# A change to a kernel

A Trainium2 kernel in raw Bass. Each change is traced through the code before it is run; then its result is given, and at the end why.

## The inputs

The reference program's inputs, by name, type and shape:

~~~text
L0_attn_x: float32 [2, 1024, 128]
L0_attn_w_q: float32 [128, 128]
L0_attn_b_q: float32 [128]
L0_attn_w_k: float32 [128, 128]
L0_attn_b_k: float32 [128]
L0_attn_w_v: float32 [128, 128]
L0_attn_b_v: float32 [128]
L0_attn_w_out: float32 [128, 128]
L0_attn_b_out: float32 [128]
L0_ffn_Wr: float32 [48, 128]
L0_ffn_W1: float32 [48, 4, 128, 128]
L0_ffn_b1: float32 [48, 4, 128]
L0_ffn_W2: float32 [48, 4, 128, 32]
L0_ffn_b2: float32 [48, 4, 32]
L1_attn_Wq: float32 [128, 128]
L1_attn_bq: float32 [128]
L1_attn_Wkd: float32 [128, 64]
L1_attn_bkd: float32 [64]
L1_attn_Wku: float32 [32, 256]
L1_attn_bku: float32 [256]
L1_attn_Wo: float32 [128, 128]
L1_attn_bo: float32 [128]
L1_ffn_centroids: float32 [8, 128]
L1_ffn_ln_g: float32 [8, 128]
L1_ffn_ln_b: float32 [8, 128]
L1_ffn_w1: float32 [8, 128, 512]
L1_ffn_b1: float32 [8, 512]
L1_ffn_w2: float32 [8, 512, 128]
L1_ffn_b2: float32 [8, 128]
~~~

## The kernel

This version passes the check below. Parts that the changes do not touch are left out, as marked.

~~~python
import concourse.bass as bass
from concourse import mybir
from contextlib import ExitStack
def build(nc, a, out):
    fp32 = mybir.dt.float32
    bf16 = mybir.dt.bfloat16
    u32 = mybir.dt.uint32
    ALU = mybir.AluOpType
    ACT = mybir.ActivationFunctionType
    AX = mybir.AxisListType
    x_dram, wr_dram = a["L0_attn_x"], a["L0_ffn_Wr"]
    B, S, D = x_dram.shape
    P = 128
    T = B * S
    NT = T // P
    BT = S // P
# ... lines 17 to 21 left out
    EPS = 1e-5
    SC0 = float(D) ** -0.5
    NC = T // 512
    H1, DH = 16, 8
    SC1 = float(DH) ** -0.5
    E1, _, F1 = a["L1_ffn_w1"].shape
    FC = F1 // P
    LAT = a["L1_attn_Wku"].shape[0]
    GH = 4
    NG = B * H1 // GH
# ... lines 32 to 35 left out
    STEPS = []
# ... lines 37 to 39 left out
            STEPS.append((qc, kt, q0, (qc + 1) * 512 - q0))
    NSTEP = len(STEPS)
    UNITS = []
    for u in range(8):
# ... lines 44 to 51 stand in the diff
            return ctx.enter_context(nc.sbuf_tensor(name, shape, dt))
        def pb(name, shape, dt=fp32):
            return ctx.enter_context(nc.psum_tensor(name, shape, dt))
        def sem(name):
            return ctx.enter_context(nc.semaphore(name))
        xn_rows = nc.dram_tensor("xn_rows", [T, D], fp32, kind="Internal").ap()
        NACC = 4
        acc_rows = nc.dram_tensor("acc_rows", [NACC * T, D], fp32, kind="Internal").ap()
        q_scr = nc.dram_tensor("q_scr", [B, 3, NG // B, DH, GH * S], bf16, kind="Internal").ap()
        k_scr = nc.dram_tensor("k_scr", [B, 3, NG // B, DH, GH * S], bf16, kind="Internal").ap()
        m_scr = nc.dram_tensor("m_scr", [NG, 3 * GH * BT, P], bf16, kind="Internal").ap()
# ... lines 63 to 65 left out
        x_sb = sb("x_sb", [P, NT, D])
        xn = sb("xn", [P, NT, D])
        xnT = sb("xnT", [P, T])
        qk_mem = sb("qk_mem", [P, 2, T])
        qT, kT = qk_mem[:, 0, :], qk_mem[:, 1, :]
        v_sb = sb("v_sb", [P, NT, D])
        s_sb = sb("s_sb", [P, NT, D])
        stats = sb("stats", [P, NT, 6])
        mv = sb("mv", [P, NT, 2])
        rstd = sb("rstd", [P, NT])
        var_e = sb("var_e", [P, NT])
        sdev = sb("sdev", [P, NT])
# ... lines 78 to 106 left out
        nbias = sb("nbias", [P, NT])
# ... lines 108 to 126 left out
        before = sb("before", [P, P], bf16)
        onesb = sb("onesb", [P, P], bf16)
        wq1 = sb("wq1", [P, P])
        wkd = sb("wkd", [P, 2 * LAT])
        wku = sb("wku", [LAT, 2 * P])
# ... lines 132 to 136 left out
        bcol1 = sb("bcol1", [P, 2])
# ... lines 138 to 140 left out
        cenT = sb("cenT", [P, E1])
# ... lines 142 to 147 left out
        latA = hb[0:LAT, :, :].rearrange("p a n -> p (a n)")
        latB = hg[0:LAT, :, :].rearrange("p a n -> p (a n)")
        latT = w1r_flat[0:LAT, NACC * T:NACC * T + T]
        parts_mem = w2s_flat.bitcast(bf16)
        parts = [parts_mem[:, 3 * T * i:3 * T * i + 3 * T].rearrange("p (a t) -> p a t", a=3) for i in range(2)]
# ... lines 153 to 174 left out
        aff, cand, onehot, full = [rt_mem[:, i * NT * E1:(i + 1) * NT * E1] for i in range(4)]
        aff, cand, onehot = [v.rearrange("p (t e) -> p t e", e=E1) for v in (aff, cand, onehot)]
        full = full.rearrange("p (e t) -> p e t", e=E1)
        rank = rt_mem[:, 4 * NT * E1:6 * NT * E1].rearrange("p (a t e) -> p a t e", a=2, e=E1)
# ... lines 179 to 182 left out
        onehotb = sb("onehotb", [P, NT, E1], bf16)
# ... lines 184 to 192 left out
        pS = pb("pS", [P, 2, S])
        pT = pb("pT", [P, 2, 512])
        pM = pb("pM", [P, 512])
        pH = pb("pH", [P, 512])
        names = ("s_const s_xrows s_zero s_ones "
                 "s_st s_mv s_ve s_sd s_rstd s_xn s_wload s_wrload s_bload s_b1load s_b2load s_w2load "
                 "s_wtr s_wt s_xtr s_xt s_lg s_lgc s_pj s_pje_a s_pje_v "
                 "s_S s_max s_nm s_exp s_tr s_ev s_pv s_oT s_op s_ri s_fin "
                 "s_t1 s_t2 s_t3 s_tf s_hb s_sl s_we s_wn s_ctr s_cc s_so "
                 "s_k1 s_w1load s_b1load1 s_cload s_wall s_xs0 s_silu s_x1 s_af s_rt s_oh s_rk s_rkc "
# ... lines 203 to 209 stand in the diff
        s_g = [sem(f"s_gat{i}") for i in range(4)]
        s_w1 = [sem(f"s_w1_{i}") for i in range(RING)]
        s_sc = [sem(f"s_sc{i}") for i in range(2)]
# ... lines 213 to 222 left out
        def ffn_part(n):
            m = n - FFN0
# ... lines 225 to 240 left out
        def _(sp):
# ... lines 242 to 308 left out
            def load_stack(g):
# ... lines 310 to 317 left out
                for x in range(3):
                    for y in range(3):
                        r = 24 * x + 8 * y
                        for side in range(2):
                            src = (q_scr[b, x, g4], k_scr[b, y, g4])[side]
# ... lines 323 to 370 left out
        def _(pool):
# ... lines 372 to 416 left out
            def build_v(g):
# ... lines 418 to 420 left out
                src = v_sb[:, b * BT:b * BT + BT, g4 * GH * DH:(g4 + 1) * GH * DH].rearrange("p t (j d) -> p t j d", d=DH)
                pool.tensor_copy(v_ext[:, g % 2, :, :, 0:DH], src).then_inc(sm["s_ve_b"], 1)
            pool.wait_ge(sm["s_x1"], 8)
            for g in range(3):
                pool.memset(stack(1, g)[64:KM, :, :], 1.0).then_inc(sm["s_vo"], 1)
            pool.wait_ge(sm["s_v1e"], NC)
            pool.wait_ge(sm["s_vv"], NC)
            pool.wait_ge(sm["s_vo"], 3)
            pool.memset(xnT[:, :], 0.0).then_inc(sm["s_vz"], 1)
            pool.wait_ge(sm["s_vz"], 1)
            pool.memset(v_ext[:, :, :, :, DH:DH + 1], 1.0).then_inc(sm["s_vz"], 1)
# ... lines 432 to 434 left out
            pool.wait_ge(sm["s_xn"], 3 * NT)
            pool.wait_ge(sm["s_xs0"], 32)
            for t in range(NT):
                pool.indirect_dma_start(out=xs_rows, out_offset=bass.IndirectOffsetOnAxis(ap=pos[:, t:t + 1], axis=0),
                                        in_=s_sb[:, t, :], in_offset=None).then_inc(sm["s_pos"], 16)
            for n in range(NG * NSTEP + 2):
                if n < NG * NSTEP:
                    qc, kt, q0, cols = STEPS[n % NSTEP]
# ... lines 443 to 447 left out
                if n % NSTEP == NSTEP - 3 and 2 <= n // NSTEP + 1 < NG:
                    build_v(n // NSTEP + 1)
                m = n - (FFN0 + 3 * NSORT + 1)
# ... lines 451 to 457 stand in the diff
        def _(pe):
            pe.wait_ge(sm["s_const"], 3)
            pe.wait_ge(sm["s_wload"], 64)
            for j in range(4):
                last = nc.tensor.transpose(pT[:, 0, j * P:j * P + P], w_in[:, j, :], ident[:, :])
# ... lines 463 to 465 left out
            nc.tensor.transpose(pM[:, 0:E0], wr_in[:, :], ident[0:E0, 0:E0])
            for j in range(2):
                last = nc.tensor.transpose(pM[:, 64 + 96 * j:160 + 96 * j], b1_in[:, j, :], ident[0:96, 0:96])
            pe.wait_ge(sm["s_cload"], 64)
            nc.tensor.transpose(pM[:, 256:256 + E1], cen_in[:, :], ident[0:E1, 0:E1])
            last = nc.tensor.transpose(pM[:, 272:272 + 6 * E1], small_in[:, :], ident[0:6 * E1, 0:6 * E1])
            last.then_inc(sm["s_wtr"], 1)
            for c in range(NC):
                pe.wait_ge(sm["s_xn"], 4 * c + 4)
# ... lines 475 to 488 left out
            dst = [pS[:, 1, 0:512], pS[:, 1, 512:1024], pM[:, :], pH[:, :]]
# ... lines 490 to 594 left out
                if p:
                    down(p - 1)
            down(NP - 1)
            pe.wait_ge(sm["s_perm"], 3)
# ... lines 599 to 605 stand in the diff
                        pe.wait_ge(sm["s_lae"], 4)
# ... lines 607 to 612 stand in the diff
                        pe.wait_ge(sm["s_q1e"], c - 1)
                    nc.tensor.matmul(pS[:, 0, (c % 2) * 512:(c % 2) * 512 + 512], wqp[:, :],
                                     xnT[:, c * 512:c * 512 + 512], start=True, stop=True).then_inc(sm["s_q1"], 1)
                for c in (2 * b, 2 * b + 1):
                    if c % 2:
                        pe.wait_ge(sm["s_lae"], 2 * c)
                    for h in range(2):
                        last = nc.tensor.matmul(pT[0:LAT, h, :], wkd[:, h * LAT:h * LAT + LAT],
                                                xnT[:, c * 512:c * 512 + 512], start=True, stop=True)
                    last.then_inc(sm["s_la"], 1)
                for c in (2 * b, 2 * b + 1):
                    if b:
                        pe.wait_ge(sm["s_kke"], c - 1)
# ... lines 626 to 650 stand in the diff
                if u % NU == 0:
# ... lines 652 to 657 stand in the diff
                if heads == 2:
                    spans = [(j, 0, 0, keys), (j + 1, 512, 0, keys)]
                else:
                    spans = [(j, 0, 0, 512), (j, 512, 512, keys - 512)]
                for h, at, k0, w in spans:
                    diag = heads == 2 or k0
                    last = nc.tensor.matmul(pS[:, u % 2, at:at + w], stack(0, g)[0:KQ, h, qt * P:qt * P + P],
                                            stack(1, g)[0:KQ, h, k0:k0 + w], start=True, stop=not diag)
                    if diag:
                        last = nc.tensor.matmul(pS[:, u % 2, at + w - P:at + w], identb[:, :], causal[:, :],
                                                start=False, stop=True)
                last.then_inc(sm["s_u"], 1)
            def turn_m(g):
                pe.wait_ge(sm["s_msp"], 5 * g + 5)
                nc.tensor.transpose(pH[:, :].bitcast(bf16)[0:3 * GH * BT, 0:P],
                                    mparts[:, :, :, :].rearrange("p a j t -> p (a j t)"), identb[:, :]).then_inc(sm["s_mt"], 1)
            def score(n, j):
                e = GH * n + j
                g = n // NSTEP
                qc, kt, q0, cols = STEPS[n % NSTEP]
                if n % NSTEP == 0 and j == 0:
                    pe.wait_ge(sm["s_mrow"], 16 * (g + 1))
                if e >= 2:
                    pe.wait_ge(sm["s_e1"], e - 1)
                nc.tensor.matmul(pT[:, j % 2, 0:cols], stack(1, g)[0:KM, j, kt * P:kt * P + P],
                                 stack(0, g)[0:KM, j, q0:q0 + cols], start=True, stop=True).then_inc(sm["s_s1"], 1)
# ... lines 684 to 703 left out
            def ffn(j, sub):
                if sub == 0:
# ... lines 706 to 708 left out
                    nc.tensor.transpose(pH[:, 0:P], xs_in[:, j % 4, :], ident[:, :]).then_inc(sm["s_fa"], 1)
# ... lines 710 to 722 left out
            def turn_heads(c):
                pe.wait_ge(sm["s_nrm"], NG * (c // 2 + 1))
                if c:
                    pe.wait_ge(sm["s_fin1"], c)
                for t in range(4):
                    last = nc.tensor.transpose(pH[:, t * P:t * P + P], o_sb[:, 4 * c + t, :], ident[:, :])
                last.then_inc(sm["s_ot"], 1)
            def project1(c):
                pe.wait_ge(sm["s_ote"], c + 1)
                for t in range(4):
                    last = nc.tensor.matmul(pH[:, t * P:t * P + P], hs[:, c % 2, t * P:t * P + P], wo1[:, :],
                                            start=True, stop=True)
# ... lines 735 to 755 stand in the diff
                    if ffn_count(n):
                        wait_ffn(pe, ffn_count(n))
                    turn_m((n + 4) // NSTEP)
                j, sub = ffn_part(n)
                if sub >= 0:
                    pe.wait_ge(sm["s_mte"], 1 + (n + 4) // NSTEP if (n + 4) // NSTEP < NG else NG)
                    ffn(j, sub)
                for c in range(NC // 2):
                    if n == OUT0 + 4 * c:
                        if c == 0:
                            pe.wait_ge(sm["s_fce"], NSORT)
                        turn_heads(c)
                    if n == OUT0 + 4 * c + 1:
                        project1(c)
                if not last_step:
                    score(n, 3)
                if 1 <= n <= NG * NSTEP:
                    weigh(n - 1)
            for c in range(NC // 2, NC):
                turn_heads(c)
# ... lines 776 to 789 stand in the diff
                nc.vector.tensor_tensor(nw_, rs_, rs_, ALU.mult).then_inc(sm["s_rstd"], 1)
                dve.wait_ge(sm["s_rstd"], 5 * k + 2)
                nc.vector.tensor_tensor(nw_, nw_, ve_, ALU.mult).then_inc(sm["s_rstd"], 1)
                dve.wait_ge(sm["s_rstd"], 5 * k + 3)
                nc.vector.tensor_scalar(nw_, nw_, -0.5, 1.5, ALU.mult, ALU.add).then_inc(sm["s_rstd"], 1)
# ... lines 795 to 800 stand in the diff
            def route_a(dve):
                dve.wait_ge(sm["s_rt"], 1)
                nc.vector.tensor_reduce(amax[:, :], aff[:, :, :], AX.X, ALU.max).then_inc(sm["s_rt"], 1)
                dve.wait_ge(sm["s_rt"], 2)
                wide = amax[:, :].unsqueeze(2).to_broadcast([P, NT, E1])
                nc.vector.tensor_tensor(cand[:, :, :], aff[:, :, :], wide, ALU.is_equal).then_inc(sm["s_rt"], 1)
                dve.wait_ge(sm["s_rt"], 3)
                dve.wait_ge(sm["s_k1"], 10)
                em = em8[:, :].unsqueeze(1).to_broadcast([P, NT, E1])
                nc.vector.tensor_tensor(cand[:, :, :], cand[:, :, :], em, ALU.mult).then_inc(sm["s_rt"], 1)
                dve.wait_ge(sm["s_rt"], 4)
                nc.vector.tensor_reduce(emin[:, :], cand[:, :, :], AX.X, ALU.min).then_inc(sm["s_rt"], 1)
                dve.wait_ge(sm["s_rt"], 5)
                em_w = emin[:, :].unsqueeze(2).to_broadcast([P, NT, E1])
                nc.vector.tensor_tensor(onehot[:, :, :], em, em_w, ALU.is_equal).then_inc(sm["s_oh"], 1)
                nc.vector.tensor_tensor(onehotb[:, :, :], em, em_w, ALU.is_equal).then_inc(sm["s_oh"], 1)
                nc.vector.tensor_copy(smallW[:, :, 0:FC], smallT[:, 0:FC * E1].rearrange("p (e c) -> p e c", c=FC)).then_inc(sm["s_smw"], 1)
                nc.vector.tensor_copy(smallW[:, :, FC], smallT[:, FC * E1:(FC + 1) * E1]).then_inc(sm["s_smw"], 1)
                nc.vector.tensor_copy(smallW[:, :, FC + 1], smallT[:, (FC + 1) * E1:(FC + 2) * E1]).then_inc(sm["s_smw"], 1)
            def route_b(dve):
                n = 5
                def step(ins):
                    nonlocal n
                    n += 1
                    ins.then_inc(sm["s_rt"], 1)
                    dve.wait_ge(sm["s_rt"], n)
                dve.wait_ge(sm["s_rkc"], 1)
                src = rank[:, 1, :, :]
                for k in range(4):
                    sh, dst = 1 << k, cum[:, k % 2, :, :]
                    step(nc.vector.tensor_copy(dst[:, 0:sh, :], src[:, 0:sh, :]))
                    step(nc.vector.tensor_tensor(dst[:, sh:NT, :], src[:, sh:NT, :], src[:, 0:NT - sh, :], ALU.add))
                    src = dst
                count = src[:, NT - 1, :].unsqueeze(2).to_broadcast([P, E1, NT])
                step(nc.vector.tensor_tensor(full[:, :, :], count, m128[:, :].unsqueeze(1).to_broadcast([P, E1, NT]), ALU.is_gt))
                step(nc.vector.tensor_reduce(ctile[:, 0, :], full[:, :, :], AX.X, ALU.add))
                step(nc.vector.tensor_copy(ctile[:, 1, :], ctile[:, 0, :]))
                for e in range(1, E1):
                    step(nc.vector.tensor_tensor(ctile[:, 1, e:e + 1], ctile[:, 1, e:e + 1], ctile[:, 1, e - 1:e], ALU.add))
                step(nc.vector.tensor_tensor(ctile[:, 2, :], ctile[:, 1, :], ctile[:, 0, :], ALU.subtract))
                base = ctile[:, 2, :].unsqueeze(1).to_broadcast([P, NT, E1])
                step(nc.vector.tensor_tensor(cand[:, :, :], src, rank[:, 1, :, :], ALU.subtract))
                step(nc.vector.scalar_tensor_tensor(cand[:, :, :], base, float(P), cand[:, :, :], ALU.mult, ALU.add))
                nc.vector.tensor_tensor(tile_c[:, :, :], ctile[:, 1, :].unsqueeze(1).to_broadcast([P, NSORT, E1]),
                                        iota_j[:, :].unsqueeze(2).to_broadcast([P, NSORT, E1]), ALU.is_le).then_inc(sm["s_te"], 1)
                dve.wait_ge(sm["s_te"], 1)
                nc.vector.tensor_reduce(tile_f[:, :], tile_c[:, :, :], AX.X, ALU.add).then_inc(sm["s_te"], 1)
                dve.wait_ge(sm["s_te"], 2)
                nc.vector.tensor_scalar(tile_e[:, :], tile_f[:, :], float(E1 - 1), None, ALU.min).then_inc(sm["s_te"], 1)
                dve.wait_ge(sm["s_te"], 3)
                nc.vector.tensor_tensor(cand[:, :, :], cand[:, :, :], rank[:, 0, :, :], ALU.add).then_inc(sm["s_te"], 1)
                dve.wait_ge(sm["s_te"], 4)
                nc.vector.tensor_tensor(cand[:, :, :], cand[:, :, :], onehot[:, :, :], ALU.mult).then_inc(sm["s_te"], 1)
                dve.wait_ge(sm["s_te"], 5)
                nc.vector.tensor_reduce(pos_f[:, :], cand[:, :, :], AX.X, ALU.add).then_inc(sm["s_te"], 1)
                dve.wait_ge(sm["s_te"], 6)
                nc.vector.tensor_copy(pos[:, :], pos_f[:, :]).then_inc(sm["s_te"], 1)
# ... lines 858 to 861 left out
                for c in range(2):
                    nc.vector.memset(so[64 * h:64 * h + 64, :, c], float(T * (2 * c + h))).then_inc(sm["s_ones"], 1)
            for c in range(4):
# ... lines 865 to 871 stand in the diff
            dst = [pS[:, 1, 0:512], pS[:, 1, 512:1024], pM[:, :], pH[:, :]]
            for c in range(NC):
                dve.wait_ge(sm["s_pj"], 3 * c + 3)
                nc.vector.tensor_tensor(v_sb[:, 4 * c:4 * c + 4, :],
                                        dst[(3 * c + 2) % 4].rearrange("p (t d) -> p t d", d=D),
                                        bvo[:, 0:1, :].to_broadcast([P, 4, D]), ALU.add).then_inc(sm["s_pje_v"], 1)
            dve.wait_ge(sm["s_w1load"], 64)
            dve.wait_ge(sm["s_b1load1"], 96)
            for dst_, src_ in ((brow_p, brow_qk[:, :]), (wqp, wq1[:, :]), (wkp, wku[:, 0:P])):
                nc.vector.tensor_copy(dst_[:, :].rearrange("p (g d j) -> p g d j", d=DH, j=GH),
                                      src_.rearrange("p (g j d) -> p g d j", d=DH, j=GH)).then_inc(sm["s_perm"], 1)
            def finish(i):
# ... lines 884 to 890 left out
                nc.vector.scalar_tensor_tensor(s_sb[:, i, :], pH[:, 0:P], rinv[:, i:i + 1], bvo[:, 1, :],
                                               ALU.mult, ALU.add).then_inc(sm["s_fin"], 1)
            def rowmax(i):
                dve.wait_ge(sm["s_S"], i + 1)
                nc.vector.tensor_reduce(nmax[:, i:i + 1], pS[:, i % 2, :], AX.X, ALU.max, negate=True).then_inc(sm["s_max"], 1)
                dve.wait_ge(sm["s_max"], i + 1)
                nc.vector.tensor_scalar(nbias[:, i:i + 1], nmax[:, i:i + 1], SC0, None, ALU.mult).then_inc(sm["s_nm"], 1)
# ... lines 898 to 930 left out
            def columns():
                dve.wait_ge(sm["s_ctr"], 1)
                for h in range(2):
                    part = slice(64 * h, 64 * h + 64)
                    for k, dst_ in ((0, w_col), (1, i_col)):
                        src = pM[part, 256 + E0 * k:256 + E0 * k + E0].rearrange("p (n two) -> p n two", two=2)
# ... lines 937 to 953 left out
            def lift(p):
# ... lines 955 to 957 left out
                nc.vector.tensor_copy(xgT[:, p % 2, :], pT[:, p % 2, 0:P]).then_inc(sm["s_xge"], 1)
            def scale_y(p):
# ... lines 960 to 962 left out
                nc.vector.tensor_scalar(y_sb[:, p % 4, :], (pM, pH)[p % 2][:, 0:D], w_col[:, p:p + 1], None,
                                        ALU.mult).then_inc(sm["s_ysc"], 1)
            lift(0)
            for p in range(NP):
# ... lines 967 to 969 left out
                nc.vector.tensor_tensor(hb[:, p % 2, :].rearrange("p (n c) -> p n c", c=64),
                                        pS[:, p % 2, 0:512].rearrange("p (n c) -> p n c", c=64),
                                        b1T[:, 8 * p:8 * p + 8].unsqueeze(2).to_broadcast([P, 8, 64]),
                                        ALU.add).then_inc(sm["s_hbias"], 1)
                if p + 1 < NP:
                    lift(p + 1)
                if p:
# ... lines 977 to 983 stand in the diff
                    nc.vector.tensor_tensor(accs[:, 0:2, t4, :], accs[:, 0:2, t4, :], accs[:, 2:4, t4, :], ALU.add).then_inc(sm["s_sum"], 1)
                    dve.wait_ge(sm["s_sum"], 2 * c + 1)
                    nc.vector.tensor_tensor(accs[:, 0, t4, :], accs[:, 0, t4, :], accs[:, 1, t4, :], ALU.add).then_inc(sm["s_sum"], 1)
                for c in (2 * b, 2 * b + 1):
                    t4 = slice(4 * c, 4 * c + 4)
                    dve.wait_ge(sm["s_silu"], c + 1)
                    nc.vector.tensor_tensor(s_sb[:, t4, :], s_sb[:, t4, :], accs[:, 1, t4, :], ALU.mult).then_inc(sm["s_x1"], 1)
                    dve.wait_ge(sm["s_x1"], 2 * c + 1)
                    nc.vector.tensor_tensor(x_sb[:, t4, :], x_sb[:, t4, :], s_sb[:, t4, :], ALU.add).then_inc(sm["s_x1"], 1)
# ... lines 993 to 1026 stand in the diff
                dve.wait_ge(sm["s_u"], u + 1)
                if u % NU == 0 and g:
                    dve.wait_ge(sm["s_msp"], 5 * g)
                keys = (qt + 1) * P
                if heads == 2:
                    nc.vector.tensor_reduce(negm[:, j:j + 2, qt],
                                            pS[:, u % 2, :].rearrange("p (a k) -> p a k", a=2)[:, :, 0:keys],
                                            AX.X, ALU.max, negate=True).then_inc(sm["s_um"], 1)
                else:
                    nc.vector.tensor_reduce(negm[:, j, qt:qt + 1], pS[:, u % 2, 0:keys],
                                            AX.X, ALU.max, negate=True).then_inc(sm["s_um"], 1)
                if u % NU == NU - 1:
                    split_m(g)
            def split_m(g):
                dve.wait_ge(sm["s_um"], NU * (g + 1))
                if g:
                    dve.wait_ge(sm["s_mt"], g)
                nc.vector.tensor_copy(mparts[:, 0, :, :], negm[:, :, :]).then_inc(sm["s_msp"], 1)
                dve.wait_ge(sm["s_msp"], 5 * g + 1)
                nc.vector.tensor_tensor(negr[:, :, :], negm[:, :, :], mparts[:, 0, :, :], ALU.subtract).then_inc(sm["s_msp"], 1)
                dve.wait_ge(sm["s_msp"], 5 * g + 2)
                nc.vector.tensor_copy(mparts[:, 1, :, :], negr[:, :, :]).then_inc(sm["s_msp"], 1)
                dve.wait_ge(sm["s_msp"], 5 * g + 3)
                nc.vector.tensor_tensor(negr[:, :, :], negr[:, :, :], mparts[:, 1, :, :], ALU.subtract).then_inc(sm["s_msp"], 1)
                dve.wait_ge(sm["s_msp"], 5 * g + 4)
                nc.vector.tensor_copy(mparts[:, 2, :, :], negr[:, :, :]).then_inc(sm["s_msp"], 1)
            def rows_m(g):
                dve.wait_ge(sm["s_mt"], g + 1)
                if g:
                    dve.wait_ge(sm["s_mscr"], 16 * g)
                nc.vector.tensor_copy(mrows[:, :], pH[:, :].bitcast(bf16)[0:3 * GH * BT, 0:P]).then_inc(sm["s_mte"], 1)
# ... lines 1058 to 1072 left out
            def add_bias(c):
                dve.wait_ge(sm["s_pj1"], c + 1)
                if c == 0:
                    dve.wait_ge(sm["s_fc"], NSORT)
                nc.vector.tensor_tensor(s_fin[:, 4 * c:4 * c + 4, :], pH[:, :].rearrange("p (t d) -> p t d", d=D),
                                        brow1[:, 1:2, :].to_broadcast([P, 4, D]), ALU.add).then_inc(sm["s_fin1"], 1)
            def weigh_experts():
                dve.wait_ge(sm["s_al"], 1)
                nc.vector.tensor_scalar(alpha[:, 1, :], alpha[:, 0, :], 1.0, None, ALU.add).then_inc(sm["s_als"], 1)
# ... lines 1082 to 1085 left out
                for t in range(NT):
                    nc.vector.scalar_tensor_tensor(f_sb[:, t, :], f_sb[:, t, :], alpha[:, 2, t:t + 1], xn[:, t, :],
                                                   ALU.mult, ALU.add).then_inc(sm["s_als"], 1)
            def normalise(r):
                g, qc = r // 2, r % 2
                b, g4 = g // (NG // B), g % (NG // B)
                dve.wait_ge(sm["s_tr1"], r + 1)
                acc = pM[:, :].rearrange("p (t j c) -> p t j c", t=4, j=GH)
                nc.vector.reciprocal(rden[:, :, :], acc[:, :, :, DH]).then_inc(sm["s_rd1"], 1)
                dve.wait_ge(sm["s_rd1"], r + 1)
                t0 = b * BT + 4 * qc
                o = o_sb[:, t0:t0 + 4, g4 * GH * DH:(g4 + 1) * GH * DH].rearrange("p t (j d) -> p t j d", d=DH)
                nc.vector.tensor_tensor(o, acc[:, :, :, 0:DH], rden[:, :, :].unsqueeze(3).to_broadcast([P, 4, GH, DH]),
# ... lines 1099 to 1115 stand in the diff
                    fetch_w(0)
                if n == FFN0 - 1:
                    fetch_w(1)
# ... lines 1119 to 1121 left out
                if sub == 1:
# ... lines 1123 to 1125 left out
                    nc.vector.tensor_tensor(hs[:, j % 2, :].rearrange("p (c t) -> p c t", c=FC),
                                            pH[:, :].rearrange("p (c t) -> p c t", c=FC),
                                            s_tile[:, j % 2, 0:FC].unsqueeze(2).to_broadcast([P, FC, P]),
                                            ALU.add).then_inc(sm["s_fbe"], 1)
                if sub == 2:
# ... lines 1131 to 1133 left out
                    nc.vector.tensor_tensor(ys_sb[:, j % 2, :], pH[:, 0:D], b2_tile[:, j % 2, :],
                                            ALU.add).then_inc(sm["s_fce"], 1)
# ... lines 1136 to 1145 left out
                nc.vector.tensor_tensor(s_fin[:, t4, :], s_fin[:, t4, :], f_sb[:, t4, :], ALU.mult).then_inc(sm["s_fin2"], 1)
                dve.wait_ge(sm["s_fin2"], 2 * c + 1)
                nc.vector.tensor_tensor(x_sb[:, t4, :], x_sb[:, t4, :], s_fin[:, t4, :], ALU.add).then_inc(sm["s_fin2"], 1)
        @block.scalar
        def _(act):
# ... lines 1151 to 1165 left out
            dst = [pS[:, 1, 0:512], pS[:, 1, 512:1024], pM[:, :], pH[:, :]]
            for c in range(NC):
                for j in range(2):
                    n = 3 * c + j
                    act.wait_ge(sm["s_pj"], n + 1)
                    nc.scalar.activation((qT, kT)[j][:, c * 512:c * 512 + 512], dst[n % 4], ACT.Identity,
                                         bias=bqk[:, j:j + 1]).then_inc(sm["s_pje_a"], 1)
# ... lines 1173 to 1178 left out
            def move_out(i):
# ... lines 1180 to 1182 left out
                nc.scalar.copy(oT[:, :], pM[:, 0:P]).then_inc(sm["s_oT"], 1)
            for i in range(NT):
# ... lines 1185 to 1187 left out
                for h in range(2):
# ... lines 1189 to 1191 left out
                    nc.scalar.copy(probsT[:, i % 2, h * 512:h * 512 + 512], pT[:, h, :]).then_inc(sm["s_ev"], 1)
                if i == CAP // 8 + 1:
                    act.wait_ge(sm["s_wn"], 1)
                    nc.scalar.activation(slot_m[:, :], slot_v[:, :], ACT.Exp, bias=slot_s[:, 0:1],
                                         accum_out=slot_s[:, 1:2]).then_inc(sm["s_we"], 1)
            move_out(NT - 1)
            for p in range(NP):
                act.wait_ge(sm["s_hbias"], p + 1)
# ... lines 1200 to 1225 stand in the diff
                        act.wait_ge(sm["s_lat"], c - 1)
# ... lines 1227 to 1246 stand in the diff
                qc, kt, q0, cols = STEPS[n % NSTEP]
                act.wait_ge(sm["s_s1"], GH * n + j + 1)
                if n >= 2:
                    act.wait_ge(sm["s_pv1"], n - 1)
                nc.scalar.activation(pr1[:, n % 2, j, 0:cols], pT[:, j % 2, 0:cols], ACT.Exp, scale=SC1).then_inc(sm["s_e1"], 1)
            def move_heads(c):
                act.wait_ge(sm["s_ot"], c + 1)
                nc.scalar.copy(hs[:, c % 2, :], pH[:, :]).then_inc(sm["s_ote"], 1)
            for n in range(NG * NSTEP + 2):
                if n < NG * NSTEP:
# ... lines 1257 to 1264 left out
                if sub == 0:
# ... lines 1266 to 1269 left out
                    nc.scalar.activation(xlT[:, :], pH[:, 0:P], ACT.Identity, bias=s_tile[:, j % 2, FC + 1:FC + 2],
                                         scale=s_tile[:, j % 2, FC:FC + 1]).then_inc(sm["s_fae"], 1)
# ... lines 1272 to 1306 left out
~~~

## The check

Each version is built for the chip and then run in the instruction-level simulator with its race detector on. The run must end, and the outputs must be finite and agree with the reference within bounds. A version can fail by a data race, a semaphore race, a deadlock, NaN or inf, wrong values, a read of memory that it has not written, or a refusal by the build. The simulator fills memory that was never written with NaN and refuses most reads of bytes that still belong to an earlier tile.

## Change 1, to the kernel above

~~~diff
--- before.py
+++ after.py
@@ -44,8 +44,10 @@
         UNITS += [(u // 2, 1, 4 + 2 * (u % 2)), (u // 2, 1, 5 + 2 * (u % 2)), (2 * (u // 4), 2, u % 4)]
     NU = len(UNITS)
     AHEAD = NU + 8
-    FFN0 = NSTEP
+    FFN0 = 8
     OUT0 = FFN0 + 3 * NSORT + 1
+    def units_before(n):
+        return min(NG * NU, NU + 2 + 3 * n, AHEAD + 2 * n)
     ctx = ExitStack()
     with ctx:
         def sb(name, shape, dt=fp32):
@@ -203,7 +205,7 @@
                  "s_q1 s_q1e s_la s_lae s_lat s_kk s_kke s_vv s_v1e s_cp s_sub s_scr "
                  "s_u s_um s_msp s_mt s_mte s_mrow s_s1 s_e1 s_sel s_pv1 s_ace s_tr1 s_rd1 s_nrm s_ve_b "
                  "s_pos s_te s_wj s_fa s_fae s_fb s_fbe s_relu s_fc s_fce s_al s_als s_g1 s_gate "
-                 "s_fin2 s_perm s_btr s_bte s_mscr s_ot s_ote s_pj1 s_fin1 s_vz s_vo s_smw "
+                 "s_fin2 s_perm s_btr s_bte s_mscr s_ot s_ote s_pj1 s_fin1 s_vz s_vo s_smw s_lnb "
                  "s_xgt s_xge s_h s_hbias s_gelu s_y s_ysc s_accz s_sum s_out").split()
         sm = {n: sem(n) for n in names}
         s_x = [sem(f"s_xin{c}") for c in range(4)]
@@ -451,7 +453,7 @@
                 if m == 0:
                     for i in range(2):
                         pool.wait_ge(s_ysd[i], 16 * ((NSORT + 1 - i) // 2))
-                for t in range(2 * m, 2 * m + 2) if 0 <= m < NT // 2 else ():
+                for t in (m,) if 0 <= m < NT else ():
                     pool.indirect_dma_start(out=f_sb[:, t, :], out_offset=None, in_=ys_rows,
                                             in_offset=bass.IndirectOffsetOnAxis(ap=pos[:, t:t + 1], axis=0)).then_inc(sm["s_g1"], 16)
         @block.tensor
@@ -599,7 +601,7 @@
             pe.wait_ge(sm["s_ysc"], NP - 1)
             nc.tensor.transpose(pM[:, 0:2], brow_p[:, :], ident[0:2, 0:2]).then_inc(sm["s_btr"], 1)
             pe.wait_ge(sm["s_w1load"], 64)
-            for b in range(B):
+            def turn_tokens(b):
                 for c in (2 * b, 2 * b + 1):
                     pe.wait_ge(sm["s_xn"], NT + 4 * c + 4)
                     if b:
@@ -607,6 +609,7 @@
                     for j in range(4):
                         last = nc.tensor.transpose(pT[:, c % 2, j * P:j * P + P], xn[:, 4 * c + j, :], ident[:, :])
                     last.then_inc(sm["s_xtr"], 1)
+            def make_qk(b):
                 for c in (2 * b, 2 * b + 1):
                     pe.wait_ge(sm["s_xt"], NC + c + 1)
                     if b:
@@ -626,25 +629,32 @@
                     pe.wait_ge(sm["s_lat"], c + 1)
                     nc.tensor.matmul(pS[:, 1, (c % 2) * 512:(c % 2) * 512 + 512], wkp[:, :],
                                      latT[:, c * 512:c * 512 + 512], start=True, stop=True).then_inc(sm["s_kk"], 1)
+            def make_v(b):
+                for c in (2 * b, 2 * b + 1):
+                    if c >= 2:
+                        pe.wait_ge(sm["s_v1e"], c - 1)
+                    for t in range(4):
+                        last = nc.tensor.matmul((pM, pH)[c % 2][:, t * P:t * P + P], latT[:, (4 * c + t) * P:(4 * c + t + 1) * P],
+                                                wku[:, P:2 * P], start=True, stop=True)
+                    last.then_inc(sm["s_vv"], 1)
+            turn_tokens(0)
+            make_qk(0)
+            turn_tokens(1)
             pe.wait_ge(sm["s_bte"], 1)
+            make_v(0)
+            make_qk(1)
+            pe.wait_ge(sm["s_q1e"], NC)
             for t in range(NT):
-                last = nc.tensor.matmul(pM[:, t * E1:t * E1 + E1], xnT[:, t * P:t * P + P], cenT[:, :], start=True, stop=True)
+                last = nc.tensor.matmul(pS[:, 0, t * E1:t * E1 + E1], xnT[:, t * P:t * P + P], cenT[:, :], start=True, stop=True)
             last.then_inc(sm["s_af"], 1)
-            pe.wait_ge(sm["s_rt"], 1)
-            for c in range(NC):
-                if c >= 2:
-                    pe.wait_ge(sm["s_v1e"], c - 1)
-                for t in range(4):
-                    last = nc.tensor.matmul((pM, pH)[c % 2][:, t * P:t * P + P], latT[:, (4 * c + t) * P:(4 * c + t + 1) * P],
-                                            wku[:, P:2 * P], start=True, stop=True)
-                last.then_inc(sm["s_vv"], 1)
-            pe.wait_ge(sm["s_oh"], 2)
-            pe.wait_ge(sm["s_lae"], 2 * NC)
-            pe.wait_ge(sm["s_k1"], 10)
-            oh = onehotb[:, :, :].rearrange("p t e -> p (t e)")
-            nc.tensor.matmul(pT[:, 0, 0:NT * E1], before[:, :], oh, start=True, stop=True)
-            nc.tensor.matmul(pT[:, 0, NT * E1:2 * NT * E1], onesb[:, :], oh, start=True, stop=True).then_inc(sm["s_rk"], 1)
-            pe.wait_ge(sm["s_rkc"], 1)
+            make_v(1)
+            def count_earlier():
+                pe.wait_ge(sm["s_oh"], 2)
+                pe.wait_ge(sm["s_lae"], 2 * NC)
+                pe.wait_ge(sm["s_k1"], 10)
+                oh = onehotb[:, :, :].rearrange("p t e -> p (t e)")
+                nc.tensor.matmul(pT[:, 0, 0:NT * E1], before[:, :], oh, start=True, stop=True)
+                nc.tensor.matmul(pT[:, 0, NT * E1:2 * NT * E1], onesb[:, :], oh, start=True, stop=True).then_inc(sm["s_rk"], 1)
             def unit(u):
                 g = u // NU
                 j, heads, qt = UNITS[u % NU]
@@ -652,6 +662,7 @@
                     stack_ready(pe, g)
                 if u == 0:
                     pe.wait_ge(sm["s_kke"], NC)
+                    pe.wait_ge(sm["s_rt"], 1)
                 if u >= 2:
                     pe.wait_ge(sm["s_um"], u - 1)
                 keys = (qt + 1) * P
@@ -735,21 +746,25 @@
                 last.then_inc(sm["s_pj1"], 1)
             for u in range(NU):
                 unit(u)
+                if u == 1:
+                    count_earlier()
             turn_m(0)
-            for u in range(NU, AHEAD):
+            for u in range(NU, units_before(0)):
                 unit(u)
+            pe.wait_ge(sm["s_rkc"], 1)
             for n in range(NG * NSTEP + 2):
                 last_step = n >= NG * NSTEP
+                units = range(units_before(n), units_before(n + 1))
                 if not last_step:
                     score(n, 0)
+                for u in units[:1]:
+                    unit(u)
+                if not last_step:
+                    score(n, 1)
                 if n >= 2 and ends(n - 2) >= 0:
                     turn_acc(ends(n - 2))
-                if AHEAD + 2 * n < NG * NU:
-                    unit(AHEAD + 2 * n)
-                if not last_step:
-                    score(n, 1)
-                if AHEAD + 2 * n + 1 < NG * NU:
-                    unit(AHEAD + 2 * n + 1)
+                for u in units[1:]:
+                    unit(u)
                 if not last_step:
                     score(n, 2)
                 if (n + 4) % NSTEP == 0 and (n + 4) // NSTEP < NG:
@@ -776,14 +791,16 @@
                 project1(c)
         @block.vector
         def _(dve):
-            def ln_rest(turn_, k, tiles, src, dst):
-                n0, n1 = tiles[0], tiles[-1] + 1
+            def ln_var(turn_, tiles, first=None):
+                n1 = tiles[-1] + 1
                 for t in tiles:
                     dve.wait_ge(sm["s_st"], turn_ * NT + t + 1)
                     nc.vector.bn_aggr(mv[:, t, :], stats[:, t, :]).then_inc(sm["s_mv"], 1)
-                dve.wait_ge(sm["s_mv"], turn_ * NT + n1)
+                if first is not None:
+                    dve.wait_ge(sm["s_mv"], turn_ * NT + n1)
+                    nc.vector.tensor_scalar(var_e[:, first:n1], mv[:, first:n1, 1], EPS, None, ALU.add).then_inc(sm["s_ve"], 1)
+            def ln_rstd(k, n0, n1):
                 rs_, ve_, nw_ = rstd[:, n0:n1], var_e[:, n0:n1], newt[:, n0:n1]
-                nc.vector.tensor_scalar(ve_, mv[:, n0:n1, 1], EPS, None, ALU.add).then_inc(sm["s_ve"], 1)
                 dve.wait_ge(sm["s_sd"], k + 1)
                 nc.vector.reciprocal(rs_, sdev[:, n0:n1]).then_inc(sm["s_rstd"], 1)
                 dve.wait_ge(sm["s_rstd"], 5 * k + 1)
@@ -795,6 +812,7 @@
                 dve.wait_ge(sm["s_rstd"], 5 * k + 4)
                 nc.vector.tensor_tensor(rs_, rs_, nw_, ALU.mult).then_inc(sm["s_rstd"], 1)
                 dve.wait_ge(sm["s_rstd"], 5 * k + 5)
+            def ln_apply(tiles, src, dst):
                 for t in tiles:
                     nc.vector.tensor_scalar(dst[:, t, :], src[:, t, :], mv[:, t, 0:1], rstd[:, t:t + 1],
                                             ALU.subtract, ALU.mult).then_inc(sm["s_xn"], 1)
@@ -865,7 +883,9 @@
                 dve.wait_ge(s_x[c], 16)
                 for t in range(4 * c, 4 * c + 4):
                     nc.vector.bn_stats(stats[:, t, :], x_sb[:, t, :]).then_inc(sm["s_st"], 1)
-                ln_rest(0, c, range(4 * c, 4 * c + 4), x_sb, xn)
+                ln_var(0, range(4 * c, 4 * c + 4), 4 * c)
+                ln_rstd(c, 4 * c, 4 * c + 4)
+                ln_apply(range(4 * c, 4 * c + 4), x_sb, xn)
             dve.wait_ge(sm["s_bload"], 64)
             dve.wait_ge(sm["s_lg"], 1)
             nc.vector.tensor_copy(logits[:, :], pS[:, 0, :]).then_inc(sm["s_lgc"], 1)
@@ -977,7 +997,7 @@
                     scale_y(p - 1)
             scale_y(NP - 1)
             dve.wait_ge(sm["s_xrows"], 64)
-            for b in range(B):
+            def join_layers(b):
                 for c in (2 * b, 2 * b + 1):
                     t4 = slice(4 * c, 4 * c + 4)
                     dve.wait_ge(s_x[c], 16 + 16 * NACC)
@@ -993,34 +1013,49 @@
                     dve.wait_ge(sm["s_x1"], 2 * c + 2)
                     for t in range(4 * c, 4 * c + 4):
                         nc.vector.bn_stats(stats[:, t, :], x_sb[:, t, :]).then_inc(sm["s_st"], 1)
-                ln_rest(1, 4 + b, range(b * BT, b * BT + BT), x_sb, xn)
-            def join_latents(c):
-                dve.wait_ge(sm["s_lae"], 2 * c + 2)
-                half = slice(512 * (c % 2), 512 * (c % 2) + 512)
-                nc.vector.tensor_tensor(latT[:, 512 * c:512 * c + 512], latA[:, half], latB[:, half], ALU.add).then_inc(sm["s_lat"], 1)
-            for b in range(B):
+                ln_var(1, range(b * BT, b * BT + BT), b * BT)
+            def join_latents(b):
                 for c in (2 * b, 2 * b + 1):
-                    join_latents(c)
+                    dve.wait_ge(sm["s_lae"], 2 * c + 2)
+                    half = slice(512 * (c % 2), 512 * (c % 2) + 512)
+                    nc.vector.tensor_tensor(latT[:, 512 * c:512 * c + 512], latA[:, half], latB[:, half], ALU.add).then_inc(sm["s_lat"], 1)
+            def experts_stats(b):
+                for t in range(b * BT, b * BT + BT):
+                    dve.wait_ge(sm["s_xn"], NT + t + 1)
+                    nc.vector.bn_stats(stats[:, t, :], xn[:, t, :]).then_inc(sm["s_st"], 1)
+                ln_var(2, range(b * BT, b * BT + BT), 0 if b == B - 1 else None)
+            def take_parts(b):
                 bs = slice(b * S, b * S + S)
                 for st in range(2):
                     for side in range(2):
                         dve.wait_ge(sm["s_cp"], 6 * b + 2 * st + side + 1)
-                        full_ = qk_mem[:, side, bs]
-                        nc.vector.tensor_tensor(full_, full_, parts[side][:, st, bs], ALU.subtract).then_inc(sm["s_sub"], 1)
-            dve.wait_ge(sm["s_af"], 1)
-            nc.vector.tensor_copy(aff[:, :, :].rearrange("p t e -> p (t e)"), pM[:, 0:NT * E1]).then_inc(sm["s_rt"], 1)
-            for c in range(NC):
+                        rest = qk_mem[:, side, bs]
+                        nc.vector.tensor_tensor(rest, rest, parts[side][:, st, bs], ALU.subtract).then_inc(sm["s_sub"], 1)
+            def bias_v(c):
                 dve.wait_ge(sm["s_vv"], c + 1)
                 nc.vector.tensor_tensor(v_sb[:, 4 * c:4 * c + 4, :], (pM, pH)[c % 2][:, :].rearrange("p (t d) -> p t d", d=D),
                                         brow1[:, 0:1, :].to_broadcast([P, 4, D]), ALU.add).then_inc(sm["s_v1e"], 1)
-                if c == 0:
-                    route_a(dve)
-            dve.wait_ge(sm["s_rk"], 1)
-            nc.vector.tensor_copy(rank[:, :, :, :].rearrange("p a t e -> p (a t e)"), pT[:, 0, 0:2 * NT * E1]).then_inc(sm["s_rkc"], 1)
-            for t in range(NT):
-                nc.vector.bn_stats(stats[:, t, :], xn[:, t, :]).then_inc(sm["s_st"], 1)
-            ln_rest(2, 6, range(NT), xn, s_sb)
-            route_b(dve)
+            join_layers(0)
+            ln_rstd(4, 0, BT)
+            ln_apply(range(BT), x_sb, xn)
+            join_layers(1)
+            join_latents(0)
+            ln_rstd(5, BT, NT)
+            ln_apply(range(BT, NT), x_sb, xn)
+            experts_stats(0)
+            take_parts(0)
+            bias_v(0)
+            bias_v(1)
+            join_latents(1)
+            experts_stats(1)
+            take_parts(1)
+            dve.wait_ge(sm["s_af"], 1)
+            nc.vector.tensor_copy(aff[:, :, :].rearrange("p t e -> p (t e)"), pS[:, 0, 0:NT * E1]).then_inc(sm["s_rt"], 1)
+            bias_v(2)
+            bias_v(3)
+            route_a(dve)
+            ln_rstd(6, 0, NT)
+            nc.vector.scalar_tensor_tensor(nbias[:, :], mv[:, :, 0], -1.0, rstd[:, :], ALU.mult, ALU.mult).then_inc(sm["s_lnb"], 1)
             def unit(u):
                 g = u // NU
                 j, heads, qt = UNITS[u % NU]
@@ -1099,17 +1134,22 @@
                                         ALU.mult).then_inc(sm["s_nrm"], 1)
             for u in range(NU):
                 unit(u)
+                if u == 1:
+                    dve.wait_ge(sm["s_rk"], 1)
+                    nc.vector.tensor_copy(rank[:, :, :, :].rearrange("p a t e -> p (a t e)"), pT[:, 0, 0:2 * NT * E1]).then_inc(sm["s_rkc"], 1)
             rows_m(0)
-            for u in range(NU, AHEAD):
+            for u in range(NU, units_before(0)):
                 unit(u)
+            route_b(dve)
             dve.wait_ge(sm["s_scr"], 16 * 12)
             for n in range(NG * NSTEP + 2):
-                if AHEAD + 2 * n < NG * NU:
-                    unit(AHEAD + 2 * n)
+                units = range(units_before(n), units_before(n + 1))
+                for u in units[:1]:
+                    unit(u)
                 if n >= 2 and ends(n - 2) >= 0:
                     normalise(ends(n - 2))
-                if AHEAD + 2 * n + 1 < NG * NU:
-                    unit(AHEAD + 2 * n + 1)
+                for u in units[1:]:
+                    unit(u)
                 if (n + 4) % NSTEP == 0 and (n + 4) // NSTEP < NG:
                     rows_m((n + 4) // NSTEP)
                 if n == FFN0 - 2:
@@ -1200,26 +1240,24 @@
                 if p >= 2:
                     act.wait_ge(sm["s_y"], p - 1)
                 nc.scalar.activation(hg[:, p % 2, :], hb[:, p % 2, :], ACT.Gelu).then_inc(sm["s_gelu"], 1)
-            for b in range(B):
+            def silus(b):
                 for c in (2 * b, 2 * b + 1):
                     t4 = slice(4 * c, 4 * c + 4)
                     act.wait_ge(sm["s_sum"], 2 * c + 2)
                     nc.scalar.activation(accs[:, 1, t4, :], accs[:, 0, t4, :], ACT.Silu).then_inc(sm["s_silu"], 1)
-                act.wait_ge(sm["s_ve"], 4 + b + 1)
-                bt = slice(b * BT, b * BT + BT)
+            def roots(k, bt):
+                act.wait_ge(sm["s_ve"], k + 1)
                 nc.scalar.activation(sdev[:, bt], var_e[:, bt], ACT.Sqrt).then_inc(sm["s_sd"], 1)
-                if b == 0:
-                    act.wait_ge(sm["s_btr"], 1)
-                    nc.scalar.copy(bcol1[:, :], pM[:, 0:2]).then_inc(sm["s_bte"], 1)
-                    act.wait_ge(sm["s_bte"], 1)
-            for b in range(B):
+            def tokens_out(b):
                 for c in (2 * b, 2 * b + 1):
                     act.wait_ge(sm["s_xtr"], NC + c + 1)
                     nc.scalar.copy(xnT[:, c * 512:c * 512 + 512], pT[:, c % 2, :]).then_inc(sm["s_xt"], 1)
+            def q_out(b):
                 for c in (2 * b, 2 * b + 1):
                     act.wait_ge(sm["s_q1"], c + 1)
                     nc.scalar.activation(qT[:, c * 512:c * 512 + 512], pS[:, 0, (c % 2) * 512:(c % 2) * 512 + 512],
                                          ACT.Identity, bias=bcol1[:, 0:1]).then_inc(sm["s_q1e"], 1)
+            def latents(b):
                 for c in (2 * b, 2 * b + 1):
                     act.wait_ge(sm["s_la"], c + 1)
                     if b:
@@ -1227,20 +1265,47 @@
                     for h in range(2):
                         nc.scalar.activation((latA, latB)[h][:, (c % 2) * 512:(c % 2) * 512 + 512], pT[0:LAT, h, :], ACT.Gelu,
                                              bias=bkd[:, h:h + 1]).then_inc(sm["s_lae"], 1)
+            def k_out(b):
                 for c in (2 * b, 2 * b + 1):
                     act.wait_ge(sm["s_kk"], c + 1)
                     nc.scalar.activation(kT[:, c * 512:c * 512 + 512], pS[:, 1, (c % 2) * 512:(c % 2) * 512 + 512],
                                          ACT.Identity, bias=bcol1[:, 1:2]).then_inc(sm["s_kke"], 1)
-                act.wait_ge(sm["s_q1e"], 2 * b + 2)
-                act.wait_ge(sm["s_kke"], 2 * b + 2)
+            def part(b, st):
+                if st == 0:
+                    act.wait_ge(sm["s_q1e"], 2 * b + 2)
+                    act.wait_ge(sm["s_kke"], 2 * b + 2)
                 bs = slice(b * S, b * S + S)
-                for st in range(3):
-                    for side in range(2):
-                        if st:
-                            act.wait_ge(sm["s_sub"], 4 * b + 2 * (st - 1) + side + 1)
-                        nc.scalar.copy(parts[side][:, st, bs], qk_mem[:, side, bs]).then_inc(sm["s_cp"], 1)
-            act.wait_ge(sm["s_ve"], 7)
-            nc.scalar.activation(sdev[:, :], var_e[:, :], ACT.Sqrt).then_inc(sm["s_sd"], 1)
+                for side in range(2):
+                    if st:
+                        act.wait_ge(sm["s_sub"], 4 * b + 2 * (st - 1) + side + 1)
+                    nc.scalar.copy(parts[side][:, st, bs], qk_mem[:, side, bs]).then_inc(sm["s_cp"], 1)
+            silus(0)
+            roots(4, slice(0, BT))
+            act.wait_ge(sm["s_btr"], 1)
+            nc.scalar.copy(bcol1[:, :], pM[:, 0:2]).then_inc(sm["s_bte"], 1)
+            act.wait_ge(sm["s_bte"], 1)
+            tokens_out(0)
+            silus(1)
+            q_out(0)
+            latents(0)
+            roots(5, slice(BT, NT))
+            k_out(0)
+            part(0, 0)
+            tokens_out(1)
+            part(0, 1)
+            part(0, 2)
+            q_out(1)
+            latents(1)
+            k_out(1)
+            for st in range(3):
+                part(1, st)
+            roots(6, slice(0, NT))
+            act.wait_ge(sm["s_lnb"], 1)
+            for t in range(NT):
+                if t == 0:
+                    act.wait_ge(sm["s_x1"], 8)
+                nc.scalar.activation(s_sb[:, t, :], xn[:, t, :], ACT.Identity, bias=nbias[:, t:t + 1],
+                                     scale=rstd[:, t:t + 1]).then_inc(sm["s_xn"], 1)
             act.wait_ge(sm["s_oh"], 2)
             nc.scalar.activation(alpha[:, 0, :], amax[:, :], ACT.Exp, scale=-1.0).then_inc(sm["s_al"], 1)
             def exps1(n, j):
~~~

### Trace

1. The hunks, in order.
- `FFN0` goes from `NSTEP` to 8, and `units_before` is new.
- Semaphore `s_lnb` is added.
- Pool gathers one `f_sb` tile per trip instead of two (`s_g1`).
- PE is split into `turn_tokens`, `make_qk`, `make_v` and `count_earlier`. Affinities move from pM to pS[:,0], and the rank counts come after unit 1.
- Unit 0 gains a wait on `s_rt`. The PE main loop reorders units and `turn_acc`.
- DVE `ln_rest` is split in three. The third normalisation moves to ACT through `nbias`, and `route_b` moves behind the units.
- ACT is split into small functions and writes `s_sb`.

2. Sizes. `STEPS` uses 512-column query chunks and `mrows` has 3*GH*BT rows. The layout fits B=2, S=1024, NT=16, BT=8, NC=4, NG=8, with NU=24 from three entries for each of 8 trips. pS takes four banks, pT two, pM and pH one each. Causal steps give NSTEP=12 (4+8).

3. Can the first PE half overwrite pT? `turn_tokens(0)` fills both pT banks. `make_qk(0)` waits `s_xt` 5 and 6, so ACT has read both before the latent matmuls. Chunk 1 waits `s_lae` 2. `turn_tokens(1)` waits `s_lae` 4. In `make_qk(1)`, `s_xt` 7 and 8 precede chunk 2, and chunk 3 waits `s_lae` 6. Each pT reader is covered.

4. pM and pH in `make_v`. `s_bte` 1 closes the bias transpose in pM. The last `scale_y` on pH precedes the DVE `s_xn` increments that PE has already waited for, and the Trainium skill calls the VectorE queue strict FIFO. Chunks 2 and 3 wait `s_v1e` 1 and 2. The `latT` columns are covered by `s_lat` 2 and 4 in the preceding `make_qk`.

5. Do the affinities in pS[:,0] collide? `pe.wait_ge(sm["s_q1e"], NC)` closes ACT's reads of banks 0 and 1, while `k_out(1)` reads banks 2 and 3. Unit 0 overwrites bank 0 only after the new `pe.wait_ge(sm["s_rt"], 1)`, which the DVE copy of `aff` raises. Unit 1 uses pS[:,1] after `s_kke` 4. The affinity matmuls precede `make_v(1)`, so Pool's wait for `s_vv` 4 still protects `xnT` from its memset.

6. Rank counts in pT[:,0] wait `s_oh` 2 and `s_lae` 8. The two start=True matmuls use disjoint columns, so the second clears bits but no data. DVE reads after `s_rk`, and the first score waits `s_rkc` 1. No pT overlap remains.

7. Is there a cycle among the three engines?
- DVE `join_layers(0)` needs `silus(0)`, which is first on ACT. `ln_rstd(4)` needs `roots(4)`.
- ACT then waits `s_btr` and the transposes of `turn_tokens(0)`, both available. `silus(1)` needs the sums that DVE makes in `join_layers(1)` before it waits `s_silu`.
- `join_latents(0)` needs `s_lae` 4 from `latents(0)`. `roots(5)` needs `s_ve` 6, raised at the end of `join_layers(1)`.
- `k_out(0)` follows PE's wait for `s_lat`. `turn_tokens(1)` needs `s_xn` 32, which DVE raises before `take_parts(0)`.
- ACT `part(0,1)` waits `s_sub` 1 and 2, and DVE's next subtraction waits `s_cp` 3 and 4.
- `bias_v(0)`, `bias_v(1)` meet `make_v(0)`. `join_latents(1)` meets `latents(1)`, whose buffers wait `s_lat` 1 and 2.
- `roots(6)` needs `s_ve` 7, raised by `experts_stats(1)` before `take_parts(1)`.

This part runs through.

8. Statistics reuse. `s_st` and `s_mv` advance 16, 24, 32, 40, 48, which matches `turn_*NT+t+1`. Does `bn_stats` of turn 2 overwrite `stats` still being read, or `bn_aggr` overwrite a mean? It waits `s_xn` NT+t+1, which follows the apply that read `mv` and the root chain behind the earlier aggregates. `var_e` is written whole after `s_mv` 48. `s_ve` reaches 4, 5, 6, 7; `s_sd` and `s_rstd` use k=4, 5, 6. `rstd` is rewritten only after all 32 applies.

9. The moved normalisation. `nbias` becomes -mean*rstd, written after `s_rstd` 35. ACT waits `s_lnb` 1 and computes `rstd*x + nbias`, equal to the old subtract and multiply. The layer-0 readers of `nbias` are ACT instructions older than those whose `s_sd` DVE has waited for. `s_sb` is free at `s_x1` 8. The ACT increments take `s_xn` from 32 to 48 after DVE's own reached 32, so PE's waits up to 32 keep their meaning, and Pool's 3*NT marks all rows. Operands are fp32 `[P,1]` pointers, which the engine accepts.

10. Unit schedule. `units_before(0)`=26, (1)=29, (6)=44, (8)=48, (9)=50; the last trips clamp to 192. `turn_m(1)` at n=8 needs unit 47, and units to 49 are issued before it. n=20 issues to 73, n=32 to 97. No count exceeds the old `AHEAD+2*n`, so stack slots are entered no earlier. The first PE and DVE ranges agree.

11. Does the later `turn_acc` deadlock? PE puts it after score 1; DVE `normalise` precedes the remaining units, and PE issues `turn_acc` before those same units. `weigh(n-1)` remains after it.

12. `FFN0`=8. At n=8 `turn_m(1)` has no earlier ffn step; `ffn(0,0)` then waits `s_mte` 2, raised by `rows_m(1)` in the same DVE trip. At n=20 the ffn count is 12 instead of 8; `wait_ffn` is left out, but it takes the count as its argument. `fetch_w(0)` at n=6 comes after `route_b` on DVE.

13. `route_b` can now overlap scores of step 0. Its `rank` read is ordered by `s_rkc`, the counter resumes at 5 after `route_a`, and `pos` is still signalled by `s_te`. What `rt_mem` and `cum` share memory with is left out. Units 24 and 25 need stack 1 before `route_b`; SP's order is also left out. No printed line makes either fail.

14. Gathers: m runs 0 to 15, n from OUT0 on, each tile once, totalling 256 on `s_g1` as before. With `NSORT` about 23, OUT0 is 78 and the last is at 93, inside 98 trips. The call site of `weigh_experts` is left out; a call inside the loop before the last gather could block.

15. The riskiest new access is unit 0 over the affinities in bank 0, closed by the wait on `s_rt` 1. The remaining doubt lies in the unprinted aliases and in the SP and gather ordering. The forecast is a pass.

Verdict before the run: it passes the check (chance of passing: 73 in 100).

### Result

The version failed with a data race.

~~~text
PsumBankConflict: PSUM bank conflict (core 0): PE WRITE(pH) and the earlier DVE READ(pH) both use PSUM bank 7, partitions 0-31, and nothing orders them: the earlier instruction is DVE instruction #813 and engine PE is only synchronized with DVE instructions through #812.
Prior Instruction I-7228 : DVE TensorTensor wait:S[s_fc]>=23 out=[dt.float32@s_sb_set:[[2048, 128], [1, 512]]] in=[dt.float32@pH_set:[[512, 128], [1, 512]], dt.float32@brow1_set+128:[[256, 128], [0, 4], [1, 128]]] op=AluOpType.add  update:S[s_fin1]++1
Current Instruction I-4615 :  PE Matmult wait:S[s_msp]>=40 out=[dt.bfloat16@pH_set:[[1024, 96], [1, 128]]] in=[dt.bfloat16@identb_set:[[128, 128], [1, 128]], dt.bfloat16@mparts_set:[[96, 128], [1, 96]]] start_tensor_calc=True stop_tensor_calc=True is_transpose=True tile_size=(128, 128) tile_position=(0, 0)  update:S[s_mt]++1
~~~

## Trying a fix

DVE #813, the add of `add_bias(0)` waiting `s_fc` 23, reads pH. PE's transpose, waiting `s_msp` 40 = 5*7+5, is `turn_m(7)` in trip 80, and knows DVE only through #812. The changed `FFN0` sets this off: with `NSORT` 23, `OUT0` falls from 82 to 78, so `turn_heads(0)` and `project1(0)` (trips 78, 79) now precede `turn_m(7)`. `wait_ffn` likely covers only the expert steps. PE must wait `s_fin1` 1 before `turn_m(7)`; a wait there keeps the early start. The same slip follows: `turn_heads(1)` in trip 82 overwrites pH, but the `s_mte` wait needs `sub >= 0`, and expert steps likely end in trip 76. So `rows_m(7)` is unordered against it; `turn_heads(1)` needs `s_mte` `NG`.

~~~diff
--- before.py
+++ after.py
@@ -735,4 +735,5 @@
                 pe.wait_ge(sm["s_nrm"], NG * (c // 2 + 1))
                 if c:
+                    pe.wait_ge(sm["s_mte"], NG)
                     pe.wait_ge(sm["s_fin1"], c)
                 for t in range(4):
@@ -771,4 +772,6 @@
                     if ffn_count(n):
                         wait_ffn(pe, ffn_count(n))
+                    if n > OUT0 + 1:
+                        pe.wait_ge(sm["s_fin1"], 1)
                     turn_m((n + 4) // NSTEP)
                 j, sub = ffn_part(n)
~~~

The first wait closes `add_bias(0)`, the second `rows_m(7)`. Neither should block: the message shows `add_bias(0)` done before the transpose, while `rows_m(7)` must follow it, so DVE meets them in that order, and `rows_m(7)` needs nothing of PE's later trips. What remains open is the unprinted call of `weigh_experts` against gathers that now run to trip 93, and whatever memory `f_sb` shares. A pass is more likely than not. Chance of passing: 79 in 100.

The patched version passed the check.

The wait on `s_fin1`, which stands second in the diff, closes `add_bias(0)`; the wait on `s_mte`, which stands first, closes `rows_m(7)`. With both in place the race detector reports nothing; the patched version was not run on a chip. The patch cures the fault and keeps `FFN0 = 8`. No run left out the `s_mte` wait, so the need for it rests on reading the code, part of which is left out. What `wait_ffn` covers and trip 76 as the last expert step were guesses at left-out lines. Holding `OUT0` at 82 would mend the first pair too, but give up the earlier projection.

## Why change 1 failed

Two engines that use one PSUM bank and quadrant need an order made by completion waits, direct or through another engine, whichever of them comes first. Before the change the last `turn_m` preceded `turn_heads(0)`, and the expert steps likely supplied the `s_mte` wait. By the Trainium skill's PSUM page, such an overlapping write and read raises `PSUM_COLLISION` and the reader mostly gets wrong data, so a chip that overlaps them is harmed (not run).

The trace in hindsight. Step 12 went wrong. It took the new `FFN0` to "At n=8" and "At n=20", checking the ffn steps against `turn_m`, and did not ask which other users of pH the shift moves. Step 14 computed OUT0 as 78 but used it only for the gathers.

The printed loop has `if n == OUT0 + 4 * c:` and `(n + 4) % NSTEP == 0`, so the last turn, at n=80, falls between two output phases. With `FFN0 = 12` the same sum gives 82, after the turn.

The reverse pair was missed as well: before the patch `turn_heads` waits `s_nrm` and `s_fin1`, not `s_mte`. Step 15 therefore placed the remaining doubt elsewhere, and its forecast of a pass was false. The riskiest access it named, unit 0 over bank 0, was not the fault. The counts in step 10 hold.

To carry over. When a constant shifts one phase of a software pipeline against another, list every user of each shared PSUM bank by trip number to the last trip, and find the completion wait, or chain of waits, for each pair on different engines whose order or neighbours changed. Shared SBUF memory needs the same for each pair of which one writes.
